# A change to a kernel

A Trainium2 kernel in raw Bass. Each change is traced through the code before it is run; then its result is given, and at the end why.

## The kernel

This version passes the check below. Parts that the changes do not touch are left out, as marked.

~~~python
from contextlib import ExitStack
import concourse.bass as bass
from concourse import mybir
F32 = mybir.dt.float32
I32 = mybir.dt.int32
ALU = mybir.AluOpType
ACT = mybir.ActivationFunctionType
AX = mybir.AxisListType.X
P = 128
D = 128
TG = 4
NS = 4
# ... lines 13 to 16 left out
def past(eng, sem, value):
    if isinstance(value, int) and value <= 0:
        return
    eng.wait_ge(sem, value)
class Chain:
    def __init__(self, eng, sem):
        self.eng, self.sem, self.base, self.n, self.before, self.per_body, self.i = eng, sem, 0, 0, 0, None, None
    def body(self, i):
        if isinstance(i, int) and i == 0:
            self.before = self.base = self.n
        elif isinstance(i, int) and self.i == i - 1:
            self.base = self.base + self.n
        else:
            self.per_body = self.per_body or self.n
            self.base = self.before + i * self.per_body
        self.n, self.i = 0, i if isinstance(i, int) else None
    def add(self, ins):
        ins.then_inc(self.sem, 1)
        self.n += 1
        return self.n
    def upto(self, n):
# ... lines 38 to 66 stand in the diff
    chain.upto(last)
    alone(chain.eng)
    for j in range(tiles):
        last = chain.eng.bn_aggr(mv[:, j, :], stats[:, j, :])
    return last
def layer_rstd(chain, mv, ve, rs, half):
# ... lines 73 to 79 stand in the diff
                                       ALU.subtract, ALU.mult)
    return last
def layer_shift(eng, nm, mv, rs):
    return eng.scalar_tensor_tensor(out=nm[:, :], in0=mv[:, :, 0], scalar=-1.0, in1=rs[:, :],
                                    op0=ALU.mult, op1=ALU.mult)
def norm_rows(act, out, x, rs, nm):
    for j in range(TG):
        last = act.activation(out[:, j, :], x[:, j, :], ACT.Relu, bias=nm[:, j:j + 1], scale=rs[:, j:j + 1])
    return last
def leaky_relu(dve, out, z):
    return dve.scalar_tensor_tensor(out=out, in0=z, scalar=SLOPE, in1=z, op0=ALU.mult, op1=ALU.max)
class Net:
    pass
def load_weights(nc, ctx, a):
    w = Net()
    def sb(name, shape, dt=F32):
        return ctx.enter_context(nc.sbuf_tensor(name, shape, dt))
    H0 = a["L0_gnn_att_src"].shape[0]
    H3 = a["L3_gnn_att_src1"].shape[0]
    C3 = a["L3_gnn_W1"].shape[1] // P
    w.H0, w.H3, w.C3 = H0, H3, C3
    w.w0 = sb("w0", [P, D + 2 * H0])
    w.w1x = sb("w1x", [P, D])
    w.w1e = sb("w1e", [P, D])
    w.w1b = sb("w1b", [P, D])
    w.w2 = sb("w2", [P, D])
    w.w2raw = sb("w2raw", [P, D])
    w.w3 = sb("w3", [P, C3 * P + 2 * H3])
    w.w4 = sb("w4", [P, C3, D + 2])
    w.b0 = sb("b0", [P, D])
    w.b1 = sb("b1", [P, 1])
    w.b1b = sb("b1b", [P, D])
    w.b2 = sb("b2", [P, D])
    w.b3 = sb("b3", [P, C3])
    w.b3row = sb("b3row", [P, C3 * P])
# ... lines 115 to 121 stand in the diff
        prod = tmp.enter_context(nc.sbuf_tensor("prod", [P, 8, C3 * P], F32))
        w2t = tmp.enter_context(nc.psum_tensor("w2t", [P, D], F32))
        loaded = tmp.enter_context(nc.semaphore("weights_loaded"))
        ident_step = tmp.enter_context(nc.semaphore("ident_step"))
        prod_ready = tmp.enter_context(nc.semaphore("prod_ready"))
        w2_turned = tmp.enter_context(nc.semaphore("w2_turned"))
        block = tmp.enter_context(nc.Block())
        def rows(ap):
            return ap.rearrange("(a n) -> a n", a=1).to_broadcast([P, ap.shape[0]])
        loads = [
            (w.w0[:, 0:D], a["L0_gnn_W"]), (w.w1x[:, :], a["L1_gnn_W1"][0:D, :]),
            (w.w1e[:, :], a["L1_gnn_W1"][D:2 * D, :]), (w.w1b[:, :], a["L1_gnn_W2"]),
            (w.w2raw[:, :], a["L2_gnn_W"]), (w.w3[:, 0:C3 * P], a["L3_gnn_W1"]),
# ... lines 135 to 144 left out
        def _(sp):
            for dst, src in loads:
                sp.dma_start(dst, src).then_inc(loaded, 16)
        @block.gpsimd
        def _(pool):
            pool.memset(w.half[:, :], -0.5)
            pool.memset(w.ones[:, :], 1.0)
            pool.memset(w.ident[:, :], 0.0).then_inc(ident_step, 1)
            pool.wait_ge(ident_step, 1)
            pool.affine_select(out=w.ident[:, :], in_=w.ident[:, :], compare_op=ALU.not_equal, fill=1.0,
                               base=0, pattern=[[-1, P]], channel_multiplier=1).then_inc(ident_step, 1)
        @block.tensor
        def _(pe):
            pe.wait_ge(ident_step, 2)
            pe.wait_ge(loaded, 16 * len(loads))
            pe.transpose(w2t[:, :], w.w2raw[:, :], w.ident[:, :]).then_inc(w2_turned, 1)
        @block.vector
        def _(dve):
# ... lines 163 to 170 left out
            for n, (weight, row, heads, out) in enumerate(folds):
                width = weight.shape[1]
                dve.tensor_tensor(prod[:, n, 0:width], weight, row, ALU.mult).then_inc(prod_ready, 1)
# ... lines 174 to 180 left out
def dense_pass(nc, w, x_dram, tables, out_dram):
    t2_dram, t3_dram, t4_dram = tables
    N = x_dram.shape[0]
# ... lines 184 to 188 left out
    with ExitStack() as ctx:
        def sb(name, shape, dt=F32):
            return [ctx.enter_context(nc.sbuf_tensor(f"d_{name}{s}", shape, dt)) for s in range(NS)]
        def pb(name, shape):
            return [ctx.enter_context(nc.psum_tensor(f"d_{name}{s}", shape, F32)) for s in range(NS)]
        def sem(name):
            return ctx.enter_context(nc.semaphore("d_" + name))
# ... lines 196 to 204 left out
        H = sb("h", [P, TG, D])
        HT = sb("ht", [P, TG, P])
# ... lines 207 to 217 left out
        ST = [sb(f"st{k}", [P, TG, 6]) for k in range(4)]
        MV = [sb(f"mv{k}", [P, TG, 2]) for k in range(4)]
        VE = [sb(f"ve{k}", [P, TG]) for k in range(4)]
        RS = [sb(f"rs{k}", [P, TG]) for k in range(4)]
        NM = [sb(f"nm{k}", [P, TG]) for k in range(4)]
        PA = pb("pa", [P, TG, 2 * D])
        PT = [banks(pa)[:, 0] for pa in PA]
        PB = [banks(pa)[:, 1] for pa in PA]
# ... lines 226 to 231 left out
        stats_ready = [sem(f"stats_ready{k}") for k in range(4)]
        rstd_ready = [sem(f"rstd_ready{k}") for k in range(4)]
        shift_ready = [sem(f"shift_ready{k}") for k in range(4)]
        h_ready = [sem(f"h_ready{k}") for k in range(4)]
        turned = [sem(f"turned{k}") for k in range(4)]
        ht_ready = [sem(f"ht_ready{k}") for k in range(4)]
# ... lines 238 to 255 left out
            def load(u, s, r):
                past(sp, x1_ready, u + 1 - NS)
                sp.dma_start(X[s][:, :, :], rows(x_dram, u)).then_inc(x_loaded[s], 16)
            def store(dram, tile, ready, stored):
                def stage(u, s, r):
                    sp.wait_ge(ready, u + 1)
                    lo = skip if last_group(u) else 0
                    sp.dma_start(rows(dram, u)[lo:P], tile[s][lo:P, :, :]).then_inc(stored[s], 16)
# ... lines 264 to 273 left out
            def rstd(k):
                def stage(u, s, r):
                    pool.wait_ge(stats_ready[k], u + 1)
                    layer_rstd(chain, MV[k][s], VE[k][s][:, :], RS[k][s][:, :], w.half[:, :])\
                        .then_inc(rstd_ready[k], 1)
                return stage
# ... lines 280 to 300 left out
        def _(act):
            chain = Chain(act, None)
            def turn(k):
                def stage(u, s, r):
                    act.wait_ge(turned[k], u + 1)
                    act.activation(HT[s][:, :, :], PT[s][:, :, :], ACT.Copy).then_inc(ht_ready[k], 1)
                return stage
# ... lines 308 to 329 left out
            def g(u, s, r):
# ... lines 331 to 333 left out
                act.activation(G[s][:, :, :], PA[s][:, :, 0:D + 2], ACT.Copy).then_inc(g_ready, 1)
# ... lines 335 to 338 left out
        def _(pe):
            chain = Chain(pe, None)
            def turn(k):
                def stage(u, s, r):
                    pe.wait_ge(h_ready[k], u + 1)
                    if k == 0:
                        past(pe, g_ready, u + 1 - NS)
                    for j in range(TG):
                        last = pe.transpose(PT[s][:, j, :], H[s][:, j, :], w.ident[:, :])
                    last.then_inc(turned[k], 1)
                return stage
            def mm(k, weight, acc, done):
                def stage(u, s, r):
                    pe.wait_ge(ht_ready[k], u + 1)
                    for j in range(TG):
                        last = pe.matmul(acc[s][:, j, :], HT[s][:, j, :], weight, start=True, stop=True)
                    last.then_inc(done, 1)
                return stage
            def mm1(u, s, r):
                pe.wait_ge(ht_ready[1], u + 1)
                pe.matmul(PB[s][:, :, :], w.w1x[:, :], HT[s][:, :, :], start=True, stop=True).then_inc(mm1_done, 1)
# ... lines 360 to 364 left out
            def mm3(u, s, r):
                pe.wait_ge(ht_ready[3], u + 1)
# ... lines 367 to 383 left out
        def _(dve):
# ... lines 385 to 389 left out
            def stats(k):
                def stage(u, s, r):
                    if k == 0:
                        dve.wait_ge(x_loaded[s], 16 * (r + 1))
                    else:
                        dve.wait_ge(layer_in_ready[k], u + 1)
                    layer_stats(chain, layer_in[k][s], ST[k][s], MV[k][s], TG).then_inc(stats_ready[k], 1)
                return stage
            def shift(k):
                def stage(u, s, r):
                    dve.wait_ge(rstd_ready[k], u + 1)
                    dve.scalar_tensor_tensor(out=NM[k][s][:, :], in0=MV[k][s][:, :, 0], scalar=-1.0,
                                             in1=RS[k][s][:, :], op0=ALU.mult, op1=ALU.mult)\
                        .then_inc(shift_ready[k], 1)
                return stage
# ... lines 405 to 417 left out
            def x2(u, s, r):
# ... lines 419 to 422 left out
                dve.tensor_tensor(X2[s][:, :, :], PT[s][:, :, :], X1B[s][:, :, :], ALU.add).then_inc(x2_ready, 1)
# ... lines 424 to 432 left out
                leaky(C1T[s][:, :, :, :].rearrange("p c t n -> p (c t n)"),
                      C1Z[s][:, :, :].rearrange("p c n -> p (c n)")).then_inc(c1_ready, 1)
            def xh(u, s, r):
                dve.wait_ge(h_ready[3], u + 1)
                past(dve, out_ready, u + 1 - NS)
                dve.tensor_tensor(XH[s][:, :, :], H[s][:, :, :], X3[s][:, :, :], ALU.add).then_inc(xh_ready, 1)
            def l4(u, s, r):
                dve.wait_ge(z4_ready, u + 1)
                leaky(L4[s][:, :, :], Z4[s][:, :, :]).then_inc(l4_ready, 1)
            run_slots(dve, chain, groups, [
                (l2, 2), (stats(0), 0), (stats(3), 2), (shift(0), 0), (c1, 3), (shift(3), 2), (x2, 1),
# ... lines 444 to 461 stand in the diff
        self.sems.append(self.nc.alloc_semaphore(f"{self.name}_{name}"))
        return self.sems[-1]
    def sem2(self, name):
        return [self.sem(f"{name}{s}") for s in range(2)]
    def end(self):
        self.ctx.close()
        self.nc.clear_and_free_semaphores(self.sems)
        self.nc.all_engine_barrier(sem_only=True)
class Edges:
    pass
def run_units(eng, chain, units, body):
    def go(i, streams=(0, 1)):
        if chain:
            chain.body(i)
        body(i, streams)
    pairs = units // 2
    go(0)
    with eng.Fori(1, pairs - 1) as i:
        go(i)
    go(pairs - 1)
    if units % 2:
        go(pairs, (0,))
def load_edges(nc, ctx, w, a):
    e = Edges()
    E = a["dst"].shape[0]
    R = max(r for r in range(1, P + 1) if E % r == 0 and (E // r) % TG == 0)
    T = E // R
    assert (T // TG) >= 4
    e.R, e.T, e.units = R, T, T // TG
    def sb(name, shape, dt=F32):
        return ctx.enter_context(nc.sbuf_tensor("e_" + name, shape, dt))
    e.src = sb("src", [R, T], I32)
    e.dst = sb("dst", [R, T], I32)
# ... lines 495 to 507 left out
    ph = Phase(nc, "mask")
# ... lines 509 to 522 left out
    mats_ready, turned, eq_ready, tri_ready = (ph.sem(n) for n in ("mats_ready", "turned", "eq_ready", "tri_ready"))
    cnt_ready, cnt_carried = ph.sem("cnt_ready"), ph.sem("cnt_carried")
    dst = a["dst"].rearrange("(p t) -> p t", t=T)
    with nc.Block() as block, nc.allow_non_contiguous_dma("one index per partition"):
        @block.sync
        def _(sp):
            sp.dma_start(e.src[:, :], a["src"].rearrange("(p t) -> p t", t=T)).then_inc(loaded, 16)
            sp.dma_start(e.dst[:, :], dst).then_inc(loaded, 16)
            sp.dma_start(DX[:, 1:T + 1], dst).then_inc(loaded, 16)
            sp.wait_ge(edges_set, 1)
            sp.dma_start(DX[1:R, 0:1], dst[0:R - 1, T - 1:T]).then_inc(loaded, 16)
            sp.dma_start(DX[0:R - 1, T + 1:T + 2], dst[1:R, 0:1]).then_inc(loaded, 16)
        @block.gpsimd
        def _(pool):
# ... lines 537 to 539 left out
            pool.affine_select(out=e.carry[:, :], in_=e.carry[:, :], compare_op=ALU.is_gt, fill=0.0,
                               base=0, pattern=[[1, R]], channel_multiplier=-1).then_inc(tri_ready, 1)
            pool.affine_select(out=EF[:, :], in_=EF[:, :], compare_op=ALU.is_gt, fill=0.0,
                               base=0, pattern=[[-1, R]], channel_multiplier=1).then_inc(tri_ready, 1)
        @block.tensor
        def _(pe):
            pe.wait_ge(mats_ready, 2)
            pe.transpose(HB[:, :], HEADS[:, :], w.ident[0:R, 0:R]).then_inc(turned, 1)
            pe.transpose(TB[:, :], TAILS[:, :], w.ident[0:R, 0:R]).then_inc(turned, 1)
# ... lines 549 to 596 left out
    R, T = e.R, e.T
    ph = Phase(nc, name)
# ... lines 599 to 616 left out
        ph.sem(n) for n in ("arg_ready", "exp_ready", "tails_ready", "tails_carried", "own_ready", "own_turned"))
# ... lines 618 to 723 left out
def gather_rows(pool, chain, table, index, stage, tile, done, u):
    alone(pool)
    n = chain.add(pool.tensor_copy(stage[:, :], index[:, bass.ds(u * TG, TG)]))
    chain.upto(n)
    alone(pool)
    for j in range(TG):
        pool.indirect_dma_start(out=tile[:, j, :], out_offset=None, in_=table,
                                in_offset=bass.IndirectOffsetOnAxis(ap=stage[:, j:j + 1], axis=0)).then_inc(done, 16)
def scatter_rows(pool, chain, table, index, stage, tile, done, u):
    alone(pool)
    n = chain.add(pool.tensor_copy(stage[:, :], index[:, bass.ds(u * TG, TG)]))
    chain.upto(n)
    alone(pool)
    for j in range(TG):
# ... lines 738 to 837 stand in the diff
    return v[:, :, :, None].to_broadcast([v.shape[0], TG, ap.shape[1], d])
def heads(ap, h):
    return ap.rearrange("p t (h d) -> p t h d", h=h)
def tiles(ap, u):
    return ap[:, bass.ds(u * TG, TG)]
def sum_runs(nc, w, e, name, msg, H, sm, carried):
    R, units = e.R, e.units
    width = carried.shape[1]
    ph = Phase(nc, name)
    M = ph.sb2("m", [R, TG, width])
    RUN = ph.sb2("run", [R, TG, width])
    CS = ph.sb2("cs", [R, TG])
    PC = ph.ctx.enter_context(nc.psum_tensor(f"{name}_pc", [R, width], F32))
    step, run_ready, stored, tail_done = (ph.sem(n) for n in ("dve_step", "run_ready", "stored", "tail_done"))
    last_run = RUN[(units - 1) % 2][:, TG - 1, :]
    with nc.Block() as block:
        @block.vector
        def _(dve):
            chain = Chain(dve, step)
            chain.add(dve.memset(RUN[1][:, TG - 1, :], 0.0))
            def body(i, streams):
                for s in streams:
# ... lines 860 to 866 left out
                    for j in range(TG):
                        chain.upto(n)
                        before = RUN[s][:, j - 1, :] if j else RUN[1 - s][:, TG - 1, :]
# ... lines 870 to 877 left out
        def _(act):
            def body(i, streams):
                for s in streams:
                    act.wait_ge(run_ready, 2 * i + s + 1)
                    alone(act)
                    act.activation(tiles(msg, 2 * i + s), RUN[s][:, :, :], ACT.Copy).then_inc(stored, 1)
# ... lines 884 to 891 left out
def sum_layer0(nc, w, e, name, xps, xpd, edge_attr, sm, carried0, carried1):
    R, units, H = e.R, e.units, w.H0
    ph = Phase(nc, name)
    M = ph.sb2("m", [R, TG, D])
    RUN = ph.sb2("run", [R, TG, D])
# ... lines 897 to 902 left out
    ea_loaded = ph.sem2("ea_loaded")
    step, run_ready, er_ready, er_stored, a_ready, b_ready, sum_ready, tail_done = (
        ph.sem(n) for n in ("dve_step", "run_ready", "er_ready", "er_stored", "a_ready", "b_ready", "sum_ready",
                            "tail_done"))
    ea = edge_attr.rearrange("(p t) d -> p t d", p=R)
    odd = (units - 1) % 2
    with nc.Block() as block:
        @block.sync
        def _(sp):
            def body(i, streams):
                for s in streams:
                    u = 2 * i + s
                    past(sp, er_ready, u - 1)
                    sp.dma_start(EA[s][:, :, :], ea[:, bass.ds(u * TG, TG), :]).then_inc(ea_loaded[s], 16)
            run_units(sp, None, units, body)
        @block.gpsimd
        def _(pool):
            def body(i, streams):
# ... lines 921 to 932 left out
        def _(act):
            def body(i, streams):
                for s in streams:
                    u = 2 * i + s
                    act.wait_ge(er_ready, u + 1)
                    act.wait_ge(b_ready, u + 1)
                    alone(act)
                    act.activation(tiles(xpd, u), ER[s][:, :, :], ACT.Copy).then_inc(er_stored, 1)
# ... lines 941 to 951 left out
        def _(dve):
# ... lines 953 to 955 left out
            def body(i, streams):
                for s in streams:
# ... lines 958 to 966 left out
                    for j in range(TG):
                        chain.upto(n)
                        for run, new in ((RUN, M), (ER, EA)):
                            before = run[s][:, j - 1, :] if j else run[1 - s][:, TG - 1, :]
# ... lines 971 to 978 left out
                for s in streams:
# ... lines 980 to 983 left out
                    dve.tensor_tensor(tiles(xps, u), A[s][:, :, :], B[s][:, :, :], ALU.add).then_inc(sum_ready, 1)
            run_units(dve, chain, units, body)
    ph.end()
def destination_moves(sp, units, dram, tile_in, loaded, load_after, tile_out=None, ready=None, kept=None, lag=0):
    def load(u, s, r):
        if load_after is not None:
            past(sp, load_after, u + 1 - NS)
        if tile_out is tile_in and tile_out is not None:
            past(sp, kept[s], 16 * r)
        sp.dma_start(tile_in[s][:, :, :], tiles(dram, u)).then_inc(loaded[s], 16)
    def keep(u, s, r):
        sp.wait_ge(ready, u + 1)
        sp.dma_start(tiles(dram, u), tile_out[s][:, :, :]).then_inc(kept[s], 16)
    run_slots(sp, None, units, [(load, -1)] + ([(keep, lag)] if ready is not None else []))
    if ready is not None:
        for s in range(NS):
            sp.wait_ge(kept[s], 16 * len(range(s, units, NS)))
def add_carried(dve, chain, out, run, carried, lead, lead_at, u):
    alone(dve)
    n = chain.add(dve.tensor_copy(lead_at[:, :], tiles(lead, u)))
    chain.upto(n)
    for j in range(TG):
        alone(dve)
        last = dve.scalar_tensor_tensor(out=out[:, j, :], in0=carried[:, :], scalar=lead_at[:, j:j + 1],
                                        in1=run[:, bass.ds(u * TG + j, 1), :].rearrange("p a n -> p (a n)"),
                                        op0=ALU.mult, op1=ALU.add)
    return last
def bias_rows(pe, w, R, out, bias):
# ... lines 1012 to 1019 stand in the diff
    X, Z0, X1, AG, HN = (ph.sbs(n, [R, TG, D]) for n in ("x", "z0", "x1", "ag", "h"))
    X2 = ph.sbs("x2", [R, TG, D])
    HT, AT = (ph.sbs(n, [P, TG, P]) for n in ("ht", "at"))
    IDX, LEAD = ph.sbs("idx", [R, TG], I32), ph.sbs("lead", [R, TG])
    ST, MV, VE, RS, NM = (ph.sbs(n, [R, TG] + d) for n, d in (
        ("st", [6]), ("mv", [2]), ("ve", []), ("rs", []), ("nm", [])))
    PH, PG = (ph.pbs(n, [P, TG, P]) for n in ("ph", "pg"))
    scattered, loaded, kept = ph.stream_sems("scattered"), ph.stream_sems("loaded"), ph.stream_sems("kept")
    pool_step, dve_step = ph.sem("pool_step"), ph.sem("dve_step")
    (z0a_ready, z0_ready, y0_ready, ag_ready, s0_ready, x1_ready, stats_ready, rstd_ready, shift_ready, h_ready,
     turned, ht_ready, mm1_done, z1_ready, mm1b_done, x2_ready) = (ph.sem(n) for n in (
         "z0a_ready", "z0_ready", "y0_ready", "ag_ready", "s0_ready", "x1_ready", "stats_ready",
         "rstd_ready", "shift_ready", "h_ready", "turned", "ht_ready", "mm1_done", "z1_ready", "mm1b_done",
         "x2_ready"))
    with nc.Block() as block:
# ... lines 1035 to 1038 left out
        def _(pool):
            chain = Chain(pool, pool_step)
            def rstd(u, s, r):
                pool.wait_ge(stats_ready, u + 1)
                layer_rstd(chain, MV[s], VE[s][:, :], RS[s][:, :], w.half[0:R, :]).then_inc(rstd_ready, 1)
# ... lines 1044 to 1050 left out
        def _(act):
# ... lines 1052 to 1056 left out
            def norm(u, s, r):
                act.wait_ge(shift_ready, u + 1)
                past(act, turned, u + 1 - NS)
                norm_rows(act, HN[s], X1[s], RS[s], NM[s]).then_inc(h_ready, 1)
            def turn(u, s, r):
                act.wait_ge(turned, u + 1)
                act.activation(HT[s][:, :, 0:R], PH[s][:, :, 0:R], ACT.Copy)
                act.activation(AT[s][:, :, 0:R], PG[s][:, :, 0:R], ACT.Copy).then_inc(ht_ready, 1)
            def z1(u, s, r):
                act.wait_ge(mm1_done, u + 1)
                act.activation(HT[s][:, :, 0:R], PH[s][:, :, 0:R], ACT.Relu, bias=w.b1[:, 0:1]).then_inc(z1_ready, 1)
            run_slots(act, None, units, [(norm, 2), (turn, 2), (s0, 0), (z1, 2)])
        @block.tensor
        def _(pe):
            def turn(u, s, r):
# ... lines 1072 to 1075 left out
                pe.wait_ge(h_ready, u + 1)
                for j in range(TG):
                    last = pe.transpose(PH[s][:, j, 0:R], HN[s][:, j, :], w.ident[0:R, 0:R])
                last.then_inc(turned, 1)
            def mm1(u, s, r):
                pe.wait_ge(ht_ready, u + 1)
# ... lines 1082 to 1092 left out
        def _(dve):
# ... lines 1094 to 1119 left out
            def stats(u, s, r):
                dve.wait_ge(x1_ready, u + 1)
                layer_stats(chain, X1[s], ST[s], MV[s], TG).then_inc(stats_ready, 1)
            def shift(u, s, r):
                dve.wait_ge(rstd_ready, u + 1)
                layer_shift(dve, NM[s], MV[s], RS[s]).then_inc(shift_ready, 1)
# ... lines 1126 to 1131 left out
def gather_norm(nc, w, e, name, table, out, carried):
    R, units = e.R, e.units
    ph = Phase(nc, name)
    XG, HN, HR, RUN = (ph.sb2(n, [R, TG, D]) for n in ("xg", "h", "hr", "run"))
    IDX = ph.sb2("idx", [R, TG], I32)
    CS = ph.sb2("cs", [R, TG])
    ST, MV, VE, RS = ph.sb2("st", [R, TG, 6]), ph.sb2("mv", [R, TG, 2]), ph.sb2("ve", [R, TG]), ph.sb2("rs", [R, TG])
    PC = ph.ctx.enter_context(nc.psum_tensor(f"{name}_pc", [R, D], F32))
    gathered = ph.sem2("gathered")
    pool_step, dve_step, stats_ready, rstd_ready, h_ready, hr_ready, run_ready, stored, tail_done = (
        ph.sem(n) for n in ("pool_step", "dve_step", "stats_ready", "rstd_ready", "h_ready", "hr_ready", "run_ready",
                            "stored", "tail_done"))
# ... lines 1144 to 1147 left out
            def gather(i, s):
                gather_rows(pool, chain, table, e.src, IDX[s], XG[s], gathered[s], 2 * i + s)
# ... lines 1150 to 1210 left out
def layer2(nc, w, e, name, run, carried, table):
    R, units = e.R, e.units
    ph = Phase(nc, name)
    X, HN, T, X3 = (ph.sbs(n, [R, TG, D]) for n in ("x", "h", "t", "x3"))
    HT = ph.sbs("ht", [P, TG, P])
    IDX, LEAD = ph.sbs("idx", [R, TG], I32), ph.sbs("lead", [R, TG])
    ST, MV, VE, RS, NM = (ph.sbs(n, [R, TG] + d) for n, d in (
        ("st", [6]), ("mv", [2]), ("ve", []), ("rs", []), ("nm", [])))
    PT, PB = (ph.pbs(n, [P, TG, P]) for n in ("pt", "pb"))
    scattered, loaded, kept = ph.stream_sems("scattered"), ph.stream_sems("loaded"), ph.stream_sems("kept")
    (pool_step, dve_step, carried_in, sum_ready, t_ready, z2_ready, l_ready, x3_ready, stats_ready,
     rstd_ready, shift_ready, h_ready, turned, ht_ready, mm_done) = (ph.sem(n) for n in (
         "pool_step", "dve_step", "carried_in", "sum_ready", "t_ready", "z2_ready", "l_ready", "x3_ready",
         "stats_ready", "rstd_ready", "shift_ready", "h_ready", "turned", "ht_ready", "mm_done"))
# ... lines 1225 to 1231 left out
            def rstd(u, s, r):
                pool.wait_ge(stats_ready, u + 1)
                layer_rstd(chain, MV[s], VE[s][:, :], RS[s][:, :], w.half[0:R, :]).then_inc(rstd_ready, 1)
# ... lines 1235 to 1242 left out
            def norm(u, s, r):
                act.wait_ge(shift_ready, u + 1)
                past(act, t_ready, u + 1 - NS)
                norm_rows(act, HN[s], X[s], RS[s], NM[s]).then_inc(h_ready, 1)
            def turn(u, s, r):
                act.wait_ge(turned, u + 1)
                act.activation(HT[s][:, :, 0:R], PT[s][:, :, 0:R], ACT.Copy).then_inc(ht_ready, 1)
# ... lines 1250 to 1257 left out
            def turn(u, s, r):
                pe.wait_ge(t_ready, u + 1)
                past(pe, ht_ready, u + 1 - NS)
                for j in range(TG):
                    last = pe.transpose(PT[s][:, j, 0:R], T[s][:, j, :], w.ident[0:R, 0:R])
                last.then_inc(turned, 1)
            def mm(u, s, r):
                pe.wait_ge(ht_ready, u + 1)
                past(pe, z2_ready, u + 1 - NS)
                bias_rows(pe, w, R, PB[s][0:R, :, 0:D], w.b2)
                for j in range(TG):
                    last = pe.matmul(PB[s][0:R, j, 0:D], HT[s][:, j, 0:R], w.w2[:, :], start=False, stop=j == TG - 1)
                last.then_inc(mm_done, 1)
# ... lines 1271 to 1274 left out
            def stats(u, s, r):
                dve.wait_ge(loaded[s], 16 * (r + 1))
                layer_stats(chain, X[s], ST[s], MV[s], TG).then_inc(stats_ready, 1)
# ... lines 1278 to 1280 left out
            def shift(u, s, r):
                dve.wait_ge(rstd_ready, u + 1)
                layer_shift(dve, NM[s], MV[s], RS[s]).then_inc(shift_ready, 1)
# ... lines 1284 to 1300 left out
def layer3_first(nc, w, e, name, run, own, sm, carried, table):
    R, units, H, C3 = e.R, e.units, w.H3, w.C3
    W3 = C3 * P
    ph = Phase(nc, name)
    X, HN = (ph.sbs(n, [R, TG, D]) for n in ("x", "h"))
    V, SELF = (ph.sbs(n, [R, TG, W3]) for n in ("v", "self"))
    G = ph.sbs("g", [R, TG, D + 2])
    VT = ph.sbs("vt", [P, C3, TG, P])
    HT = [vt[:, 0] for vt in VT]
    IDX, LEAD = ph.sbs("idx", [R, TG], I32), ph.sbs("lead", [R, TG])
    ST, MV, VE, RS, NM = (ph.sbs(n, [R, TG] + d) for n, d in (
        ("st", [6]), ("mv", [2]), ("ve", []), ("rs", []), ("nm", [])))
    PA = ph.pbs("pa", [P, TG, W3])
    scattered, loaded, kept = ph.stream_sems("scattered"), ph.stream_sems("loaded"), ph.stream_sems("kept")
# ... lines 1315 to 1321 left out
    with nc.Block() as block:
# ... lines 1323 to 1328 left out
            def rstd(u, s, r):
                pool.wait_ge(stats_ready, u + 1)
                layer_rstd(chain, MV[s], VE[s][:, :], RS[s][:, :], w.half[0:R, :]).then_inc(rstd_ready, 1)
# ... lines 1332 to 1342 left out
            def norm(u, s, r):
                act.wait_ge(shift_ready, u + 1)
                past(act, turned, u + 1 - NS)
                past(act, xh_ready, u + 1 - NS)
                norm_rows(act, HN[s], X[s], RS[s], NM[s]).then_inc(h_ready, 1)
            def turn(u, s, r):
                act.wait_ge(turned, u + 1)
                act.activation(HT[s][:, :, 0:R], halves(PA[s])[:, 0, :, 0:R], ACT.Copy).then_inc(ht_ready, 1)
# ... lines 1351 to 1366 left out
            def turn(u, s, r):
                pe.wait_ge(h_ready, u + 1)
                past(pe, g_ready, u + 1 - NS)
                for j in range(TG):
                    last = pe.transpose(halves(PA[s])[:, 0, j, 0:R], HN[s][:, j, :], w.ident[0:R, 0:R])
                last.then_inc(turned, 1)
# ... lines 1373 to 1397 left out
        def _(dve):
            chain = Chain(dve, dve_step)
            def stats(u, s, r):
                dve.wait_ge(loaded[s], 16 * (r + 1))
                layer_stats(chain, X[s], ST[s], MV[s], TG).then_inc(stats_ready, 1)
            def shift(u, s, r):
                dve.wait_ge(rstd_ready, u + 1)
                layer_shift(dve, NM[s], MV[s], RS[s]).then_inc(shift_ready, 1)
            def edge_part(u, s, r):
# ... lines 1407 to 1410 left out
                dve.tensor_tensor(heads(V[s][:, :, :], H), heads(V[s][:, :, :], H),
                                  per_head(sm.rd, u, W3 // H), ALU.mult).then_inc(v_ready, 1)
            def own_part(u, s, r):
                dve.wait_ge(mm_done, u + 1)
                alone(dve)
                dve.tensor_tensor(heads(SELF[s][:, :, :], H), heads(PA[s][0:R, :, :], H),
                                  per_head(sm.ws, u, W3 // H), ALU.mult).then_inc(self_ready, 1)
# ... lines 1418 to 1423 left out
def gather_last(nc, w, e, name, table, out):
    R, units = e.R, e.units
    ph = Phase(nc, name)
    XG = ph.sb2("xg", [R, TG, D + 2])
    IDX = ph.sb2("idx", [R, TG], I32)
    gathered = ph.sem2("gathered")
    pool_step, stored = ph.sem("pool_step"), ph.sem("stored")
    with nc.Block() as block:
        @block.gpsimd
        def _(pool):
            chain = Chain(pool, pool_step)
            def body(i, streams):
                for s in streams:
                    u = 2 * i + s
                    past(pool, stored, u - 1)
                    gather_rows(pool, chain, table, e.src, IDX[s], XG[s], gathered[s], u)
            run_units(pool, chain, units, body)
        @block.scalar
        def _(act):
            def body(i, streams):
                for s in streams:
                    act.wait_ge(gathered[s], 16 * TG * (i + 1))
                    alone(act)
                    act.activation(tiles(out, 2 * i + s), XG[s][:, :, :], ACT.Copy).then_inc(stored, 1)
            run_units(act, None, units, body)
    ph.end()
def layer3_second(nc, w, e, name, run, own, sm, carried, out_dram):
    R, units = e.R, e.units
    ph = Phase(nc, name)
    X, V, SELF, Y, OUT = (ph.sbs(n, [R, TG, D]) for n in ("x", "v", "self", "y", "out"))
    IDX, LEAD = ph.sbs("idx", [R, TG], I32), ph.sbs("lead", [R, TG])
    scattered, loaded = ph.stream_sems("scattered"), ph.stream_sems("loaded")
    pool_step, dve_step, carried_in, v_ready, self_ready, y_ready, l_ready, out_ready = (
        ph.sem(n) for n in ("pool_step", "dve_step", "carried_in", "v_ready", "self_ready", "y_ready", "l_ready",
                            "out_ready"))
# ... lines 1459 to 1501 left out
class Weights:
    def __init__(self, nc, ctx, name, e, H):
        self.w, self.ws, self.rd, self.lrd = (
            ctx.enter_context(nc.sbuf_tensor(f"{name}_{n}", [e.R, H, e.T], F32)) for n in ("w", "ws", "rd", "lrd"))
def sparse_pass(nc, ctx, w, a, tables, out_dram):
    t2, t3, t4 = tables
    e = load_edges(nc, ctx, w, a)
    R, T = e.R, e.T
    e.x = nc.dram_tensor("dst_rows", (R, T, D), F32).ap()
    H0, H3, W3 = w.H0, w.H3, w.C3 * P
    ns = D + H0
    big = ctx.enter_context(nc.sbuf_tensor("big", [R, T, max(ns + D + 2 * H0, W3 + H3, 2 * (D + 2))], F32))
    al = ctx.enter_context(nc.sbuf_tensor("al", [R, T, 2 * H3], F32))
    c0 = ctx.enter_context(nc.sbuf_tensor("c0", [R, D], F32))
    c1 = ctx.enter_context(nc.sbuf_tensor("c1", [R, D], F32))
    c3 = ctx.enter_context(nc.sbuf_tensor("c3", [R, W3], F32))
# ... lines 1518 to 1524 stand in the diff
    layers01(nc, w, e, "l01", src0[:, :, 0:D], dst0[:, :, 0:D], sm4, c0, c1, t2)
# ... lines 1526 to 1533 stand in the diff
    layer3_first(nc, w, e, "l3", src3[:, :, 0:W3], own, sm4, c3, t4)
    src4 = big[:, :, D + 2:2 * (D + 2)]
    gather_last(nc, w, e, "g4", t4, src4)
    edge_softmax(nc, w, e, "q4", 1, src4[:, :, D:D + 1], own[:, :, D:D + 1], own[:, :, D + 1:D + 2], 0.0, sm1, True)
    sum_runs(nc, w, e, "s4", src4[:, :, 0:D], 1, sm1, c0)
    layer3_second(nc, w, e, "l4", src4[:, :, 0:D], own, sm1, c0, out_dram)
class sm4_as:
    def __init__(self, sm, H):
        self.w, self.ws, self.rd, self.lrd = (t[:, 0:H, :] for t in (sm.w, sm.ws, sm.rd, sm.lrd))
def gnn_kernel(nc, a, out):
    N = a["x"].shape[0]
    with ExitStack() as ctx:
        t2 = nc.dram_tensor("t2", (N, D), F32).ap()
        t3 = nc.dram_tensor("t3", (N, D), F32).ap()
        t4 = nc.dram_tensor("t4", (N, D + 2), F32).ap()
# ... lines 1549 to 1570 left out
~~~

## The check

Each version is built for the chip and then run in the instruction-level simulator with its race detector on. The run must end, and the outputs must be finite and agree with the reference within bounds. A version can fail by a data race, a semaphore race, a deadlock, NaN or inf, wrong values, a read of memory that it has not written, or a refusal by the build. The simulator fills memory that was never written with NaN and refuses most reads of bytes that still belong to an earlier tile. The race detector takes semaphore waits and drains, with what follows from them, as order. Queue order serves between TensorE's matmuls and transposes, except in the row-tile case below; on another engine it does not order a compute instruction's write after an earlier compute instruction's read, whatever the distance. It also counts as data races, when nothing orders them, two engines on one PSUM bank and 32-partition quadrant, reads included; two matmuls from different row tiles of one tiling mode into one bank and quadrant; and two Pool instructions in which different Q7 cores both read or both write the same 16 partitions, the cores being counted from each operand's start partition. A wait on an engine's compute instruction covers its earlier compute instructions. Most reads of SBUF or PSUM bytes last written under another tensor's name are refused, padding included.

## Change 1, to the kernel above

~~~diff
--- before.py
+++ after.py
@@ -38,29 +38,29 @@
         self.eng.wait_ge(self.sem, self.base + n)
 def alone(eng):
     eng.nop(nofuse=True)
-def run_slots(eng, chain, units, order):
+def run_slots(eng, chain, units, order, ns=NS):
     lags = [lag for _, lag in order]
     chain = chain or Chain(eng, None)
     def slot(i, c):
         for stage, lag in order:
-            u, r = NS * i + (c - lag), i + (c - lag) // NS
+            u, r = ns * i + (c - lag), i + (c - lag) // ns
             if not (isinstance(u, int) and not 0 <= u < units):
-                stage(u, (c - lag) % NS, r)
-    peeled = 1 - (-max(lags) // NS) if max(lags) > 0 else 1
-    assert units // NS > peeled and min(lags) >= -(units % NS)
-    for n in range(min(lags), NS * peeled):
+                stage(u, (c - lag) % ns, r)
+    peeled = 1 - (-max(lags) // ns) if max(lags) > 0 else 1
+    assert units // ns > peeled and min(lags) >= -(units % ns)
+    for n in range(min(lags), ns * peeled):
         before = chain.n
-        slot(n // NS, n % NS)
-    per_body = NS * (chain.n - before)
+        slot(n // ns, n % ns)
+    per_body = ns * (chain.n - before)
     ahead = chain.n
-    with eng.Fori(peeled, units // NS) as i:
+    with eng.Fori(peeled, units // ns) as i:
         chain.base, chain.n = ahead + (i - peeled) * per_body, 0
-        for c in range(NS):
+        for c in range(ns):
             slot(i, c)
         assert chain.n == per_body
-    chain.base, chain.n = ahead + (units // NS - peeled) * per_body, 0
-    for n in range(units // NS * NS, units + max(lags)):
-        slot(n // NS, n % NS)
+    chain.base, chain.n = ahead + (units // ns - peeled) * per_body, 0
+    for n in range(units // ns * ns, units + max(lags)):
+        slot(n // ns, n % ns)
 def layer_stats(chain, x, stats, mv, tiles):
     for j in range(tiles):
         last = chain.add(chain.eng.bn_stats(stats[:, j, :], x[:, j, :]))
@@ -73,7 +73,7 @@
     alone(chain.eng)
     n = chain.add(chain.eng.tensor_scalar(ve, mv[:, :, 1], EPS, None, ALU.add))
     chain.upto(n)
-    return chain.eng.tensor_tensor(rs, ve, half, ALU.pow)
+    return chain.eng.tensor_tensor(rs, ve, half[:, 0:ve.shape[1]], ALU.pow)
 def layer_norm(chain, x, mv, rs, h, tiles):
     for j in range(tiles):
         last = chain.eng.tensor_scalar(h[:, j, :], x[:, j, :], mv[:, j, 0:1], rs[:, j:j + 1],
@@ -115,7 +115,7 @@
     w.b4 = sb("b4", [P, D])
     w.ident = sb("ident", [P, P])
     w.ones = sb("ones", [1, P])
-    w.half = sb("half", [P, TG])
+    w.half = sb("half", [P, 2 * TG])
     with ExitStack() as tmp:
         att = [tmp.enter_context(nc.sbuf_tensor(f"att{k}", [P, n], F32))
                for k, n in enumerate((D, D, C3 * P, C3 * P, D, D))]
@@ -444,18 +444,19 @@
                 (stats(2), 1), (z0, 0), (y0, 0), (shift(2), 1), (x1, 0), (stats(1), 0), (xh, 2), (l4, 3),
                 (shift(1), 0), (z2, 1)])
 class Phase:
-    def __init__(self, nc, name):
+    def __init__(self, nc, name, ns=NS):
+        self.ns = ns
         self.nc, self.name, self.ctx, self.sems = nc, name, ExitStack(), []
     def sb(self, name, shape, dt=F32):
         return self.ctx.enter_context(self.nc.sbuf_tensor(f"{self.name}_{name}", shape, dt))
     def sb2(self, name, shape, dt=F32):
         return [self.sb(f"{name}{s}", shape, dt) for s in range(2)]
     def sbs(self, name, shape, dt=F32):
-        return [self.sb(f"{name}{s}", shape, dt) for s in range(NS)]
+        return [self.sb(f"{name}{s}", shape, dt) for s in range(self.ns)]
     def pbs(self, name, shape):
-        return [self.ctx.enter_context(self.nc.psum_tensor(f"{self.name}_{name}{s}", shape, F32)) for s in range(NS)]
+        return [self.ctx.enter_context(self.nc.psum_tensor(f"{self.name}_{name}{s}", shape, F32)) for s in range(self.ns)]
     def stream_sems(self, name):
-        return [self.sem(f"{name}{s}") for s in range(NS)]
+        return [self.sem(f"{name}{s}") for s in range(self.ns)]
     def pb2(self, name, shape):
         return [self.ctx.enter_context(self.nc.psum_tensor(f"{self.name}_{name}{s}", shape, F32)) for s in range(2)]
     def sem(self, name):
@@ -738,100 +739,115 @@
         pool.indirect_dma_start(out=table, out_offset=bass.IndirectOffsetOnAxis(ap=stage[:, j:j + 1], axis=0),
                                 in_=tile[:, j, :], in_offset=None, bounds_check=table.shape[0] - 1,
                                 oob_is_err=False).then_inc(done, 16)
-def project_ends(nc, w, e, name, source_table, keep_dst, weight, widths, outs):
+def project_ends(nc, w, e, name, source_table, keep_dst, weight, main, att, lags):
     R, units = e.R, e.units
-    ph = Phase(nc, name)
-    XG = ph.sb2("xg", [R, TG, D])
-    IDX = ph.sb2("idx", [R, TG], I32)
-    H = ph.sb2("h", [R, TG, D])
-    HT = ph.sb2("ht", [P, TG, P])
-    ST = ph.sb2("st", [R, TG, 6])
-    MV = ph.sb2("mv", [R, TG, 2])
-    VE = ph.sb2("ve", [R, TG])
-    RS = ph.sb2("rs", [R, TG])
-    PT = ph.pb2("pt", [P, TG, P])
-    wide = [512 if x > 256 else 256 if x > 128 else 128 for x in widths]
-    PW = [ph.ctx.enter_context(nc.psum_tensor(f"{name}_pw{s}", [R, TG, wide[s]], F32)) for s in range(2)]
-    gathered = ph.sem2("gathered")
-    kept = ph.sem("kept")
+    ns = 3
+    ph = Phase(nc, name, ns)
+    XG, H = (ph.sbs(n, [R, 2, TG, D]) for n in ("xg", "h"))
+    IDX = ph.sbs("idx", [R, 2, TG], I32)
+    HT = ph.sbs("ht", [P, 2, TG, P])
+    ST, MV, VE, RS = (ph.sbs(n, [R, 2 * TG] + d) for n, d in (("st", [6]), ("mv", [2]), ("ve", []), ("rs", [])))
+    NM = ph.sbs("nm", [R, TG])
+    PT = ph.pbs("pt", [P, 2, TG, P])
+    PATT = ph.ctx.enter_context(nc.psum_tensor(f"{name}_patt", [R, ns, len(att), TG, 8], F32))
+    gathered_src, gathered_dst = ph.stream_sems("gathered_src"), ph.stream_sems("gathered_dst")
+    kept = ph.stream_sems("kept")
     pool_step, dve_step = ph.sem("pool_step"), ph.sem("dve_step")
-    stats_ready, rstd_ready, h_ready, turned, ht_ready, mm_done, saved = (
-        ph.sem(n) for n in ("stats_ready", "rstd_ready", "h_ready", "turned", "ht_ready", "mm_done", "saved"))
-    index = [e.src, e.dst]
-    gathers = (0, 1) if keep_dst else (0,)
+    stats_ready, rstd_ready, shift_ready, src_ready, dst_ready, turned, ht_ready, mm_done, saved = (
+        ph.sem(n) for n in ("stats_ready", "rstd_ready", "shift_ready", "src_ready", "dst_ready", "turned",
+                            "ht_ready", "mm_done", "saved"))
+    def product(s, side, columns):
+        if columns.stop - columns.start == D:
+            return PT[s][0:R, side]
+        return PT[s][0:R].rearrange("p b t n -> p (b t n)").rearrange("p (t n) -> p t n", t=TG)
     with nc.Block() as block:
         @block.sync
         def _(sp):
-            def body(i, streams):
-                if keep_dst:
-                    sp.wait_ge(gathered[1], 16 * TG * (i + 1))
-                    sp.dma_start(tiles(e.x, i), XG[1][:, :, :]).then_inc(kept, 16)
-                else:
-                    past(sp, h_ready, 2 * i)
-                    sp.dma_start(XG[1][:, :, :], tiles(e.x, i)).then_inc(gathered[1], 16)
-            run_units(sp, None, 2 * units, body)
+            def keep(u, s, r):
+                sp.wait_ge(gathered_dst[s], 16 * TG * (r + 1))
+                sp.dma_start(tiles(e.x, u), XG[s][:, 1]).then_inc(kept[s], 16)
+            def load(u, s, r):
+                past(sp, dst_ready, u + 1 - ns)
+                sp.dma_start(XG[s][:, 1], tiles(e.x, u)).then_inc(gathered_dst[s], 16)
+            run_slots(sp, None, units, [(keep, 1)] if keep_dst else [(load, -1)], ns)
             if keep_dst:
-                sp.wait_ge(kept, 16 * units)
+                wait_streams(sp, kept, units, 16)
         @block.gpsimd
         def _(pool):
             chain = Chain(pool, pool_step)
-            def gather(i, s):
-                gather_rows(pool, chain, source_table, index[s], IDX[s], XG[s], gathered[s], i)
-            for s in gathers:
-                gather(0, s)
-            def body(i, streams):
-                for s in streams:
-                    u = 2 * i + s
-                    pool.wait_ge(stats_ready, u + 1)
-                    layer_rstd(chain, MV[s], VE[s][:, :], RS[s][:, :], w.half[0:R, :]).then_inc(rstd_ready, 1)
-                    if s in gathers and not (isinstance(i, int) and i == units - 1):
-                        pool.wait_ge(h_ready, u + 1)
-                        if s == 1:
-                            pool.wait_ge(kept, 16 * (i + 1))
-                        gather(i + 1, s)
-            run_units(pool, chain, 2 * units, body)
+            def gather_src(u, s, r):
+                past(pool, src_ready, u + 1 - ns)
+                gather_rows(pool, chain, source_table, e.src, IDX[s][:, 0], XG[s][:, 0], gathered_src[s], u)
+            def gather_dst(u, s, r):
+                past(pool, dst_ready, u + 1 - ns)
+                past(pool, kept[s], 16 * r)
+                gather_rows(pool, chain, source_table, e.dst, IDX[s][:, 1], XG[s][:, 1], gathered_dst[s], u)
+            def rstd(u, s, r):
+                pool.wait_ge(stats_ready, u + 1)
+                layer_rstd(chain, MV[s], VE[s][:, :], RS[s][:, :], w.half[0:R, :]).then_inc(rstd_ready, 1)
+            run_slots(pool, chain, units, [(gather_src, 0)] + ([(gather_dst, 0)] if keep_dst else [])
+                      + [(rstd, lags["rstd"])], ns)
         @block.scalar
         def _(act):
-            def body(i, streams):
-                for s in streams:
-                    act.wait_ge(turned, 2 * i + s + 1)
-                    act.activation(HT[s][:, :, 0:R], PT[s][:, :, 0:R], ACT.Relu).then_inc(ht_ready, 1)
-                for s in streams:
-                    act.wait_ge(mm_done, 2 * i + s + 1)
-                    alone(act)
-                    act.activation(outs[s][:, bass.ds(i * TG, TG), :], PW[s][:, :, 0:widths[s]], ACT.Copy)\
-                        .then_inc(saved, 1)
-            run_units(act, None, 2 * units, body)
+            def norm(u, s, r):
+                act.wait_ge(shift_ready, u + 1)
+                past(act, turned, u + 1 - ns)
+                norm_rows(act, H[s][:, 0], XG[s][:, 0], RS[s], NM[s]).then_inc(src_ready, 1)
+            def turn(u, s, r):
+                act.wait_ge(turned, u + 1)
+                for side in (0, 1):
+                    last = act.activation(HT[s][:, side, :, 0:R], PT[s][:, side, :, 0:R], ACT.Relu)
+                last.then_inc(ht_ready, 1)
+            def save(u, s, r):
+                act.wait_ge(mm_done, u + 1)
+                alone(act)
+                for side, columns, out in main:
+                    act.activation(out[:, bass.ds(u * TG, TG), :], product(s, side, columns), ACT.Copy)
+                for k, (side, columns, out) in enumerate(att):
+                    last = act.activation(out[:, bass.ds(u * TG, TG), :],
+                                          PATT[:, s, k, :, 0:columns.stop - columns.start], ACT.Copy)
+                last.then_inc(saved, 1)
+            run_slots(act, None, units, [(save, lags["save"]), (norm, lags["norm"]), (turn, lags["ht"])], ns)
         @block.tensor
         def _(pe):
-            def body(i, streams):
-                for s in streams:
-                    pe.wait_ge(h_ready, 2 * i + s + 1)
+            def turn(u, s, r):
+                pe.wait_ge(src_ready, u + 1)
+                pe.wait_ge(dst_ready, u + 1)
+                past(pe, saved, u + 1 - ns)
+                for side in (0, 1):
                     for j in range(TG):
-                        last = pe.transpose(PT[s][:, j, 0:R], H[s][:, j, :], w.ident[0:R, 0:R])
-                    last.then_inc(turned, 1)
-                for s in streams:
-                    u = 2 * i + s
-                    pe.wait_ge(ht_ready, u + 1)
-                    past(pe, saved, u - 1)
+                        last = pe.transpose(PT[s][:, side, j, 0:R], H[s][:, side, j, :], w.ident[0:R, 0:R])
+                last.then_inc(turned, 1)
+            def mm(u, s, r):
+                pe.wait_ge(ht_ready, u + 1)
+                for side, columns, out in main:
                     for j in range(TG):
-                        last = pe.matmul(PW[s][:, j, 0:widths[s]], HT[s][:, j, 0:R], weight[s], start=True, stop=True)
-                    last.then_inc(mm_done, 1)
-            run_units(pe, None, 2 * units, body)
+                        pe.matmul(product(s, side, columns)[:, j, :], HT[s][:, side, j, 0:R], weight[:, columns],
+                                  start=True, stop=True)
+                for k, (side, columns, out) in enumerate(att):
+                    for j in range(TG):
+                        last = pe.matmul(PATT[:, s, k, j, 0:columns.stop - columns.start], HT[s][:, side, j, 0:R],
+                                         weight[:, columns], start=True, stop=True)
+                last.then_inc(mm_done, 1)
+            run_slots(pe, None, units, [(mm, lags["mm"]), (turn, lags["norm"])], ns)
         @block.vector
         def _(dve):
             chain = Chain(dve, dve_step)
-            def body(i, streams):
-                for s in streams:
-                    u = 2 * i + s
-                    dve.wait_ge(gathered[s], (16 * TG if s in gathers else 16) * (i + 1))
-                    layer_stats(chain, XG[s], ST[s], MV[s], TG).then_inc(stats_ready, 1)
-                for s in streams:
-                    u = 2 * i + s
-                    dve.wait_ge(rstd_ready, u + 1)
-                    past(dve, turned, u - 1)
-                    layer_norm(chain, XG[s], MV[s], RS[s], H[s], TG).then_inc(h_ready, 1)
-            run_units(dve, chain, 2 * units, body)
+            def stats(u, s, r):
+                dve.wait_ge(gathered_src[s], 16 * TG * (r + 1))
+                dve.wait_ge(gathered_dst[s], (16 * TG if keep_dst else 16) * (r + 1))
+                alone(dve)
+                layer_stats(chain, XG[s][:, :, :, :].rearrange("p b t n -> p (b t) n"), ST[s], MV[s], 2 * TG)\
+                    .then_inc(stats_ready, 1)
+            def shift(u, s, r):
+                dve.wait_ge(rstd_ready, u + 1)
+                layer_shift(dve, NM[s], MV[s][:, 0:TG], RS[s][:, 0:TG]).then_inc(shift_ready, 1)
+            def norm(u, s, r):
+                dve.wait_ge(rstd_ready, u + 1)
+                past(dve, turned, u + 1 - ns)
+                layer_norm(chain, XG[s][:, 1], MV[s][:, TG:2 * TG], RS[s][:, TG:2 * TG], H[s][:, 1], TG)\
+                    .then_inc(dst_ready, 1)
+            run_slots(dve, chain, units, [(shift, lags["norm"]), (norm, lags["norm"]), (stats, 1)], ns)
     ph.end()
 def per_head(ap, u, d):
     v = ap[:, :, bass.ds(u * TG, TG)].rearrange("p h t -> p t h")
@@ -1012,8 +1028,8 @@
     pe.matmul(out, w.ones[0:1, 0:R], bias[0:1, None, :].to_broadcast([1, out.shape[1], bias.shape[1]]),
               start=True, stop=False)
 def wait_streams(eng, sems, units, each):
-    for s in range(NS):
-        eng.wait_ge(sems[s], each * len(range(s, units, NS)))
+    for s, sem in enumerate(sems):
+        eng.wait_ge(sem, each * len(range(s, units, len(sems))))
 def layers01(nc, w, e, name, out0, agg1, sm, carried0, carried1, table):
     R, units, H = e.R, e.units, w.H0
     ph = Phase(nc, name)
@@ -1518,7 +1534,11 @@
     sm4 = Weights(nc, ctx, "sm4", e, max(H0, H3))
     sm1 = sm4_as(sm4, 1)
     src0, dst0 = big[:, :, 0:ns], big[:, :, ns:ns + D + 2 * H0]
-    project_ends(nc, w, e, "p0", a["x"], True, (w.w0[:, 0:ns], w.w0[:, :]), (ns, D + 2 * H0), (src0, dst0))
+    project_ends(nc, w, e, "p0", a["x"], True, w.w0,
+                 [(0, slice(0, D), src0[:, :, 0:D]), (1, slice(0, D), dst0[:, :, 0:D])],
+                 [(0, slice(D, D + H0), src0[:, :, D:D + H0]),
+                  (1, slice(D, D + 2 * H0), dst0[:, :, D:D + 2 * H0])],
+                 dict(rstd=1, norm=2, ht=3, mm=3, save=3))
     edge_softmax(nc, w, e, "q0", H0, src0[:, :, D:D + H0], dst0[:, :, D:D + H0], dst0[:, :, D + H0:D + 2 * H0],
                  1e-16, sm4, False)
     sum_layer0(nc, w, e, "s0", src0[:, :, 0:D], dst0[:, :, 0:D], a["edge_attr_128"], sm4, c0, c1)
@@ -1526,8 +1546,10 @@
     gather_norm(nc, w, e, "g2", t2, big[:, :, 0:D], c0)
     layer2(nc, w, e, "l2", big[:, :, 0:D], c0, t3)
     src3 = big[:, :, 0:W3 + H3]
-    project_ends(nc, w, e, "p3", t3, False, (w.w3[:, 0:W3 + H3], w.w3[:, W3:W3 + 2 * H3]),
-                 (W3 + H3, 2 * H3), (src3, al[:, :, :]))
+    project_ends(nc, w, e, "p3", t3, False, w.w3,
+                 [(0, slice(0, W3), src3[:, :, 0:W3])],
+                 [(0, slice(W3, W3 + H3), src3[:, :, W3:W3 + H3]), (1, slice(W3, W3 + 2 * H3), al[:, :, :])],
+                 dict(rstd=1, norm=2, ht=3, mm=4, save=5))
     edge_softmax(nc, w, e, "q3", H3, src3[:, :, W3:W3 + H3], al[:, :, 0:H3], al[:, :, H3:2 * H3], 0.0, sm4, True)
     sum_runs(nc, w, e, "s3", src3[:, :, 0:W3], H3, sm4, c3)
     own = big[:, :, 0:D + 2]
~~~

### Trace

**Step 1. The diff, hunk by hunk.**
- `run_slots` gains `ns=NS`; unit, slot, peel and asserts use it.
- `layer_rstd` slices `half[:, 0:ve.shape[1]]`; `w.half` widens to `[P, 8]`.
- `Phase` gains `ns`; `sbs`, `pbs` and `stream_sems` make `self.ns` copies.
- `project_ends` is rewritten from `run_units` bodies to `run_slots` stages with three slots. XG, H, IDX, HT, ST, MV, VE and RS hold both sides; NM is new. PSUM is PT (three) and one PATT. Semaphores include `gathered_src/dst`, `kept` per slot, `shift_ready`, `src_ready`, `dst_ready`, `turned`, `ht_ready`, `mm_done`, `saved`.
- `wait_streams` counts over the list's own length.
- The `p0` call passes `dict(rstd=1, norm=2, ht=3, mm=3, save=3)`; the `p3` call passes `dict(rstd=1, norm=2, ht=3, mm=4, save=5)`.

**Step 2. `run_slots` with ns=3.** For slot number n a stage with lag L handles unit n − L, since `u = ns * i + (c - lag)`. For lags up to 3, `peeled = 1 - (-3 // 3)` = 2; for lag 5 it is 3. The assert then needs `units // 3 > 3`, so units ≥ 12. `layers01` uses lag 2 with NS=4, so peeled is 2 and `units // 4 > 2` already forces units ≥ 12. That assert holds. The other assert, for `[(load, -1)]` in `p3`, needs `units % 3` to be at least 1. E is not printed, so this cannot be settled, and nothing is rested on it.

**Step 3. `half`.** VE has 8 columns in `project_ends` and 4 elsewhere. `pool.memset(w.half[:, :], -0.5)` fills all eight columns under the same name, so both slices read written bytes.

**Step 4. PSUM space.** PT[s] is 2·4·128·4 = 4096 bytes per partition, two banks; three make six banks. PATT for `p0` is 3·2·4·8·4 = 768 bytes, one bank. The total is seven of eight banks. Each transposed side is 4·128·4 = 2048 bytes, one bank. Main products of 128 columns use the side's own bank, so no output crosses a bank. SBUF cannot be summed from the printed lines.

**Step 5. Front of the pipeline in `p0`, first units.** Pool at n=0 runs `gather_src(0)` and `gather_dst(0)`; `past` passes because u + 1 − 3 is negative and r is 0. At n=1 it gathers unit 1 and runs `rstd(0)`, which waits `stats_ready` ≥ 1. DVE at n=1 runs `stats(0)`, waiting 64 on each gather semaphore, which is TG=4 DMAs of 16. At n=2 DVE runs `shift(0)`, `norm(0)`, `stats(1)`. Is NM written before ACT reads it? `layer_shift(...).then_inc(shift_ready, 1)` precedes `act.wait_ge(shift_ready, u + 1)`, which closes that. H side 0 is written by ACT (`src_ready`) and side 1 by DVE (`dst_ready`); PE `turn` waits on both.

**Step 6. ACT in `p0`.** The order is `[(save, lags["save"]), (norm, lags["norm"]), (turn, lags["ht"])]`, with lags 3, 2, 3.
- n=2: `save(-1)` and `turn(-1)` are skipped; `norm(0)` runs and raises `src_ready` to 1.
- n=3: `save(0)`, then `norm(1)`, then `turn(0)`.

Can `save(0)` start before `turn(0)`? `save` begins with `act.wait_ge(mm_done, u + 1)`, that is `mm_done` ≥ 1. The only increment is at the end of PE `mm`.

**Step 7. PE in `p0`.** The order is `[(mm, lags["mm"]), (turn, lags["norm"])]`, with lags 3, 2.
- n=2: `turn(0)` waits `src_ready` ≥ 1 and `dst_ready` ≥ 1, both reached, and raises `turned` to 1.
- n=3: `mm(0)` waits `pe.wait_ge(ht_ready, u + 1)`, that is `ht_ready` ≥ 1.

The only increment of `ht_ready` is `last.then_inc(ht_ready, 1)` in ACT `turn`. For unit 0 that instruction stands behind `save(0)` in ACT's stream at n=3.

**Step 8. Does anything break the cycle?** ACT `save(0)` waits for `mm(0)`; `mm(0)` waits for ACT `turn(0)`; `turn(0)` is later in the same ACT stream. The Trainium skill describes each engine as having its own instruction stream and sequencer, with ScalarE's queue strict FIFO, so `turn(0)` cannot pass the blocked wait. `ht_ready` is at 0 at this point, as a fresh semaphore of Phase `p0`, and no other printed line raises it. The `if` in `slot` skips only units outside 0..units−1, and unit 0 is inside. The cycle is closed on every schedule. The removed code ran all the ACT transposes of a body before its `mm_done` waits; the new order drops that.

**Step 9. Does a fault come before that point?** Up to n=3 no slot is reused except as Pool gathers unit 3: `past(pool, src_ready, 1)` and `past(pool, dst_ready, 1)` are satisfied by `norm(0)` on ACT and DVE, and `kept[s]` ≥ 16 covers the store of unit 0. The DVE norm and `stats` read XG before `dst_ready` rises. No race is found there.

**Step 10. `p3`, briefly.** Lags are ht=3, mm=4, save=5, so ACT at slot n runs `save(n-5)` and `turn(n-3)`; the cycle above is absent. PATT is one bank for all three slots, though. `mm(n-3)` on PE at slot n+1 follows `turn(n-2)`, which waits only `saved` ≥ n − 4, covering `save(n-5)`. `save(n-4)` may then read PATT while `mm(n-3)` writes the same bank on the same partitions. The Trainium skill's PSUM page counts that as a collision whatever the columns. The fault is possible, but `p3` comes after `p0`.

**Step 11. Weighing.** In `p0` the cycle of steps 6 to 8 is met at the first unit on every schedule, before any `p3` instruction. The PATT bank conflict ranks second. The run is expected to stop with ACT waiting on `mm_done`, PE on `ht_ready`, and the other engines behind them.

Verdict before the run: it deadlocks (chance of passing: 3 in 100).

### Result

The version deadlocked.

~~~text
DeadlockException: Deadlock detected!
simulate(): machine quiescent with 41 timeline(s) still parked — deadlock:
  core 0 I-3428: parked on SemWait { wait: SyncWait { sync_type: semaphore, id: 177, ant_name: Some("p0_gathered_dst1"), wait_mode: sem_ge_imm, wait_value: Some(128), wait_reg: None }, receive_overhead_ns: 0 }
  core 0 I-3628: parked on SemWait { wait: SyncWait { sync_type: semaphore, id: 187, ant_name: Some("p0_src_ready"), wait_mode: sem_ge_imm, wait_value: Some(2), wait_reg: None }, receive_overhead_ns: 8 }
  core 0 I-3945: parked on SemWait { wait: SyncWait { sync_type: semaphore, id: 191, ant_name: Some("p0_mm_done"), wait_mode: sem_ge_imm, wait_value: Some(1), wait_reg: None }, receive_overhead_ns: 4 }
  core 0 I-4196: parked on SemWait { wait: SyncWait { sync_type: semaphore, id: 190, ant_name: Some("p0_ht_ready"), wait_mode: sem_ge_imm, wait_value: Some(1), wait_reg: None }, receive_overhead_ns: 29 }
[cut]
~~~

## Trying a fix

Steps 6 to 8 found this cycle: `p0_mm_done` ≥ 1 is ACT's `save(0)`, `p0_ht_ready` ≥ 1 is PE's `mm(0)`. With `ht=2`, `turn(0)` precedes `save(0)`. The PATT collision of step 10 is mended by `save=4` in `p3`, placing `save(u)` before `turn(u+1)`.

~~~diff
--- before.py
+++ after.py
@@ -1539,5 +1539,5 @@
                  [(0, slice(D, D + H0), src0[:, :, D:D + H0]),
                   (1, slice(D, D + 2 * H0), dst0[:, :, D:D + 2 * H0])],
-                 dict(rstd=1, norm=2, ht=3, mm=3, save=3))
+                 dict(rstd=1, norm=2, ht=2, mm=3, save=3))
     edge_softmax(nc, w, e, "q0", H0, src0[:, :, D:D + H0], dst0[:, :, D:D + H0], dst0[:, :, D + H0:D + 2 * H0],
                  1e-16, sm4, False)
@@ -1550,5 +1550,5 @@
                  [(0, slice(0, W3), src3[:, :, 0:W3])],
                  [(0, slice(W3, W3 + H3), src3[:, :, W3:W3 + H3]), (1, slice(W3, W3 + 2 * H3), al[:, :, :])],
-                 dict(rstd=1, norm=2, ht=3, mm=4, save=5))
+                 dict(rstd=1, norm=2, ht=3, mm=4, save=4))
     edge_softmax(nc, w, e, "q3", H3, src3[:, :, W3:W3 + H3], al[:, :, 0:H3], al[:, :, H3:2 * H3], 0.0, sm4, True)
     sum_runs(nc, w, e, "s3", src3[:, :, 0:W3], H3, sm4, c3)
~~~

In both phases `mm(u+1)` waits for `turn(u+1)`, which ACT runs after `save(u)`, so PATT has one user at a time. PE `turn(u)` waits only for `save(u-3)`, already placed in an earlier slot, so no cycle returns. The buffers keep their size and the peeled counts stay 2 and 3. The remaining risk is a race or a bad read in the rewritten phases or in left-out lines that the deadlock hid. Chance of passing: 85 in 100.

The patched version passed the check.

The pass confirms that the reordered stages remove the deadlock; the patched version was not run on a chip. It cures the fault and keeps the three slots. `save=4` gives up the overlap of `save(u)` with `mm(u+1)` in `p3`; that hunk was not run alone, so its need rests on the counts of step 10 and not on a run. The forecast says PE `turn(u)` waits "only" for `save(u-3)`; it also has `pe.wait_ge(src_ready, u + 1)` and `pe.wait_ge(dst_ready, u + 1)`.

## Why change 1 failed

A wait at the head of a strict FIFO queue may rest only on work that needs nothing behind it in that queue. The FIFO is the Trainium skill's statement on ScalarE; the stage order is the code's. Before the change, each body issued both streams' `ht_ready` activations ahead of its first `mm_done` wait. A chip would hang too.

The trace in hindsight. Steps 6 to 8 decided it, and their counts hold. Step 8 speaks of "ACT transposes" in the removed code; PE made the transposes, and ACT's instructions there were Relu activations that read them from PSUM into HT.

The doubt in step 2 is settled: the kernel was built and simulated, so the `run_slots` asserts held, `units % 3` of at least 1 for `load` included. SBUF, left unsummed in step 4, was no bar either.

Step 10's second fault was not reached by the failing run. Its counts hold: `turn(n-2)` waits `saved` ≥ n − 4, and the `ht_ready` that `mm(n-3)` waits for comes from ACT `turn(n-3)`, which stands ahead of `save(n-4)`, so `save(n-4)` is not ordered before `mm(n-3)`, and all PATT slots share one bank. In the patched version ACT issues `save(u)` ahead of `turn(u+1)` in the same slot, and PE's wait on `ht_ready` for `mm(u+1)` covers both.

To carry over. When loop bodies become lagged stages, list each engine's stages for one slot number; where a consumer and the producer it depends on for the same unit through another engine have equal lag on the same in-order queue, the producer must come first in the list. For the same unit, a producer with the greater lag comes too late wherever it is listed.
